# A change to a kernel

A Trainium2 kernel in Tile for eight cores. Each change is traced through the code before it is run; then its result is given, and at the end why.

## The inputs

From the reference program:

~~~python
kernel_name = 'mk_flamingo_gated_d2_seqx_r8_2fed6c'
~~~

The reference program's inputs, by name, type and shape, before any split over the cores:

~~~text
x: bfloat16 [8, 128, 256]
ctx_2048: bfloat16 [8, 128, 256]
g_xattn: bfloat16 [2]
g_ffn: bfloat16 [2]
L0_xattn_ssm_kernel: bfloat16 [16, 256]
L0_xattn_D: bfloat16 [16]
L0_ffn_w_gate: bfloat16 [256, 8]
L0_ffn_w_gate_up: bfloat16 [8, 256, 256]
L0_ffn_w_down: bfloat16 [8, 128, 256]
L0_ffn_w_sh_gate_up: bfloat16 [256, 1024]
L0_ffn_w_sh_down: bfloat16 [512, 256]
L1_ffn_w_router: bfloat16 [256, 32]
L1_ffn_corr_bias: bfloat16 [32]
L1_ffn_gate_w: bfloat16 [32, 256, 176]
L1_ffn_up_w: bfloat16 [32, 256, 176]
L1_ffn_down_w: bfloat16 [32, 176, 256]
L1_ffn_sh_gate_w: bfloat16 [256, 352]
L1_ffn_sh_up_w: bfloat16 [256, 352]
L1_ffn_sh_down_w: bfloat16 [352, 256]
~~~

## The kernel

This version passes the check below. Lines that stand in the diff are not repeated here, as marked.

~~~python
import concourse.bass as bass
import concourse.tile as tile
from concourse import mybir
from concourse.masks import make_identity
BF = mybir.dt.bfloat16
HF = mybir.dt.float16
F32 = mybir.dt.float32
F32R = mybir.dt.float32r
ALU = mybir.AluOpType
ACTF = mybir.ActivationFunctionType
AX = mybir.AxisListType
def input_shard_spec():
    b = ("core_a", "core_b", "hbm")
    return {"x": (b, None, None), "ctx_2048": (b, None, None)}
def bc(ap, axis, n):
    ap = ap.unsqueeze(axis)
    shape = list(ap.shape)
    shape[axis] = n
    return ap.to_broadcast(shape)
def kernel(tc, ins, outs):
    nc = tc.nc
    V, S, G, PE = nc.vector, nc.scalar, nc.gpsimd, nc.tensor
    out = outs[0]
    x, ctx = ins["x"], ins["ctx_2048"]
    ker, D = ins["L0_xattn_ssm_kernel"], ins["L0_xattn_D"]
    with tc.sbuf_pool(name="w", bufs=1) as W, tc.sbuf_pool(name="a", bufs=1) as A, tc.sbuf_pool(name="r", bufs=3) as R, tc.sbuf_pool(name="p4", bufs=5) as P4, tc.sbuf_pool(name="stg", bufs=4) as ST, \
            tc.psum_pool(name="ps", bufs=8) as PS, tc.tile_pool(name="dr", bufs=1, space=bass.MemoryType.DRAM) as DR, tc.manual_schedule():
        def bank(dt=F32, name="bank"):
            n = 512 if dt in (F32, F32R) else 1024
            return PS.tile([128, n], dt, name=name, tag="b")
        def warm(lhsT, rhs, n):
            junk = bank(F32, "junk")
            for _ in range(n):
                PE.matmul(junk[:, 0:rhs.free_size()], lhsT=lhsT, rhs=rhs, start=True, stop=True)
        z = A.tile([1, 128], BF, name="z")
        V.memset(z[:], 0.0)
        ctx_sb = A.tile([128, 256], BF, name="ctx_sb")
        nc.sync.dma_start(out=ctx_sb[:], in_=ctx[0])
        kr = ker[:, :]
        scr = DR.tile([1, 256], BF, name="scr")
        x_sb = A.tile([128, 256], BF, name="x_sb")
        nc.scalar.dma_start(out=x_sb[:], in_=x[0])
        wz = A.tile([128, 512], BF, name="wz")
        V.memset(wz[:], 0.0)
        eps = A.tile([128, 1], F32, name="eps")
        V.memset(eps[:], 1e-5)
        dummy = A.tile([128, 1], F32, name="dummy")
# ... lines 48 to 58 stand in the diff
        d_sb = A.tile([128, 1], BF, name="d_sb")
        da = D[:]
        nc.sync.dma_start(out=d_sb[:], in_=bass.AP(da.tensor, 0, [[1, 16], [0, 8], [1, 1]]))
        nc.sync.dma_start(out=Ff[:, 0:127], in_=bass.AP(scr[:].tensor, 1, [[1, 128], [1, 127]]))
        idb = A.tile([128, 128], BF, name="idb")
        G.memset(idb[:], 0.0)
        G.affine_select(out=idb[:], in_=idb[:], pattern=[[-1, 128]], compare_op=ALU.not_equal, fill=1.0, base=0, channel_multiplier=1)
        tri = A.tile([128, 128], BF, name="tri")
        G.memset(tri[:], 1.0)
        G.affine_select(out=tri[:], in_=tri[:], pattern=[[1, 128]], compare_op=ALU.is_ge, fill=0.0, base=-127, channel_multiplier=1)
        wg0 = W.tile([128, 2, 8], BF, name="wg0")
        nc.sync.dma_start(out=wg0[:], in_=ins["L0_ffn_w_gate"][:, :].rearrange("(p k) e -> p k e", k=2))
        sgu0 = W.tile([128, 2, 1024], BF, name="sgu0")
        nc.sync.dma_start(out=sgu0[:], in_=ins["L0_ffn_w_sh_gate_up"][:, :].rearrange("(p k) f -> p k f", k=2))
        gu0 = W.tile([128, 8, 2, 256], BF, name="gu0")
        nc.sync.dma_start(out=gu0[:].rearrange("p e k f -> p e (k f)"), in_=ins["L0_ffn_w_gate_up"][:, :, :].rearrange("e (p k) f -> p e (k f)", k=2))
        sd0 = W.tile([128, 4, 256], BF, name="sd0")
        nc.sync.dma_start(out=sd0[:], in_=ins["L0_ffn_w_sh_down"][:, :].rearrange("(b p) h -> p b h", p=128))
        wd0 = W.tile([128, 8, 256], BF, name="wd0")
        nc.sync.dma_start(out=wd0[:], in_=ins["L0_ffn_w_down"][:, :, :].rearrange("e p h -> p e h"))
        wr1 = W.tile([128, 2, 32], BF, name="wr1")
# ... lines 80 to 105 stand in the diff
        sel = A.tile([128, 8, 144], F32R, name="sel")
        selF = sel[:].rearrange("p a b -> p (a b)")
        G.memset(sel[:].bitcast(F32), 0.0)
        s0 = A.tile([128, 16], F32, name="s0")
        V.tensor_reduce(out=s0[:].rearrange("q (h j) -> q h j", h=2), in_=idb[:].rearrange("q (h i j) -> q h j i", h=2, i=8), axis=AX.X, op=ALU.add)
        Rp = A.tile([128, 8, 128], F32R, name="Rp")
        Rp3 = Rp[:].rearrange("q p (r j) -> q (p r) j", j=8)
        V.tensor_copy(Rp3[:, 0:64, :], bc(idb[:, 0:64], 2, 8))
        G.tensor_copy(Rp3[:, 64:128, :], bc(idb[:, 64:128], 2, 8))
        hs = A.tile([128, 16], F32, name="hs")
        V.tensor_reduce(out=hs[:], in_=idb[:].rearrange("q (h i) -> q h i", h=16), axis=AX.X, op=ALU.add)
        hmf = A.tile([128, 8], F32, name="hmf")
        V.tensor_reduce(out=hmf[:], in_=idb[:].rearrange("q (p r) -> q p r", p=8), axis=AX.X, op=ALU.add)
        hmb = A.tile([128, 8], BF, name="hmb")
        def relay(eng, nm, c, n=1):
            dst, src = {"gw": gw, "uw": uw}[nm][c], stage[nm, c]
            for i in range(n):
                e = slice(8 // n * i, 8 // n * (i + 1))
                o, a = dst[:, :, e, :], src[:, e, :, :].rearrange("p e k m -> p k e m")
                o, a = o.bitcast(mybir.dt.int32), a.bitcast(mybir.dt.int32)
                eng.tensor_copy(o, a)
        def ln_stats(src, table, stats=None):
            if stats is None:
                st = R.tile([128, 6], F32, name="st", tag="st")
                V.bn_stats(out=st[:], in_=src)
                stats = st[:]
            mv = R.tile([128, 2], F32, name="mv", tag="mv")
            V.bn_aggr(out=mv[:], in_=stats)
            sd = R.tile([128, 1], F32, name="sd", tag="sd")
            S.activation(out=sd[:], in_=mv[:, 1:2], func=ACTF.Sqrt, bias=eps[:, 0:1])
            if table is not None:
                S.activation(out=dummy[:], in_=eps[:], func=table)
            V.reciprocal(mv[:, 1:2], sd[:])
            return mv
        crev = A.tile([128, 2, 128], BF, name="crev")
        pst = list(ctx_sb[:].ap[0])
        for lb in range(2):
            V.tensor_copy(crev[:, lb, :], bass.AP(ctx_sb[:].tensor, ctx_sb[:].offset + lb * 128 + 127, [pst, [-1, 128]]))
        cps = bank(BF, "cps")
        for lb in range(2):
            PE.transpose(cps[:, 256 + lb * 128:256 + (lb + 1) * 128], crev[:, lb, :], idb[:])
# ... lines 147 to 152 stand in the diff
        sd = A.tile([128, 1], F32, name="sd_0")
        S.activation(out=sd[:], in_=mv[:, 1:2], func=ACTF.Sqrt, bias=eps[:, 0:1])
        warm(wz[:, 0:128], wz[:, 0:256], 6)
        q0 = A.tile([128, 256], F32R, name="q0")
        kv = A.tile([128, 2, 16, 8, 8], HF, name="kv")
        def kvmul(eng, hh, lbs=(0, 1)):
# ... lines 159 to 167 stand in the diff
            for ph in range(2):
                PE.matmul(rp[:, ph * 256:ph * 256 + 256], lhsT=Rp[:, pp * 2 + ph, :], rhs=q0[:], start=True, stop=True)
            qr[pp] = A.tile([128, 512], F32, name=f"qr{pp}")
            S.copy(out=qr[pp][:], in_=rp[:])
        ys = {}
        def ymm(pp):
            y = ys[pp] = bank(F32, "y")
            for ph in range(2):
                p = pp * 2 + ph
                for h2 in range(2):
                    h = 2 * p + h2
                    rows = slice(64 * h2, 64 * h2 + 64)
                    PE.matmul(y[rows, ph * 256:ph * 256 + 256], lhsT=kv[:, 0, h, :, :].rearrange("p i j -> p (i j)"), rhs=Ft[:, h, :], start=True, stop=False)
                    PE.matmul(y[rows, ph * 256 + 128:ph * 256 + 256], lhsT=kv[:, 1, h, :, :].rearrange("p i j -> p (i j)"), rhs=Ft[:, h, 0:128], start=False, stop=True)
        order = [1, 2, 3, 0]
        yqs = {}
        def yqmul(pp):
            yqs[pp] = R.tile([128, 512], F32R, name="yq", tag="yq")
            V.tensor_tensor(out=yqs[pp][:], in0=ys[pp][:], in1=qr[pp][:], op=ALU.mult)
        def ored(pp):
            for ph in range(2):
                p = pp * 2 + ph
                PE.matmul(o0[:, 0:256], lhsT=selF[:, p * 128:(p + 1) * 128], rhs=yqs[pp][:, ph * 256:ph * 256 + 256],
                          start=(pp == order[0] and ph == 0), stop=(pp == order[-1] and ph == 1))
        kvmul(V, 4, (0,))
        V.reciprocal(mv[:, 1:2], sd[:])
        kvmul(G, 8)
        V.tensor_scalar(out=q0[:], in0=x_sb[:], scalar1=mv[:, 0:1], scalar2=mv[:, 1:2], op0=ALU.subtract, op1=ALU.mult)
# ... lines 196 to 216 stand in the diff
            PE.transpose(cps2[:, lb * 128:(lb + 1) * 128], ctx_sb[:, lb * 128:(lb + 1) * 128], idb[:])
        S.copy(out=cT[:].rearrange("p a b -> p (a b)"), in_=cps2[:, 0:256])
# ... lines 219 to 245 stand in the diff
        mq = A.tile([128, 128], HF, name="mq")
        G.memset(mq[:], 0.0)
        G.affine_select(out=mq[:], in_=mq[:], pattern=[[-1, 128]], compare_op=ALU.is_ge, fill=-40000.0, base=0, channel_multiplier=1)
        mk = A.tile([128, 128], HF, name="mk")
        G.memset(mk[:], 0.0)
# ... lines 251 to 258 stand in the diff
        for c in range(4):
            relay(G, "gw", c)
            relay(G, "uw", c)
        def ln_T(src, nm, table, stats=None):
            mv = ln_stats(src[:], table, stats)
            xn = R.tile([128, 256], HF, name="xn", tag="xn")
            V.tensor_scalar(out=xn[:], in0=src[:], scalar1=mv[:, 0:1], scalar2=mv[:, 1:2], op0=ALU.subtract, op1=ALU.mult)
            tp = bank(HF, "tp")
            xv = xn[:].rearrange("p (a k) -> p k a", k=2)
            for k in range(2):
                PE.transpose(tp[:, k * 128:(k + 1) * 128], xv[:, k, :], idh[:])
            xT = A.tile([128, 2, 128], HF, name=nm)
            V.tensor_copy(xT[:].rearrange("p a b -> p (a b)"), tp[:, 0:256])
            return xT
        xT = ln_T(x1, "xT0", ACTF.Silu)
        lg = bank(F32, "lg")
        for k in range(2):
            PE.matmul(lg[:, 0:8], lhsT=xT[:, k, :], rhs=wg0[:, k, :], start=(k == 0), stop=(k == 1))
        def proj(dst, wsel):
            for b in range(4):
                for k in range(2):
                    PE.matmul(dst[:, b * 128:(b + 1) * 128], lhsT=wsel(b, k), rhs=xT[:, k, :], start=(k == 0), stop=(k == 1))
        gps, ups, sls = [], [], []
        def gate(unit):
            gp = bank(F32, "gp")
            e0 = (unit - 1) * 4
            proj(gp, (lambda b, k: sgu0[:, k, b * 128:(b + 1) * 128]) if unit == 0 else (lambda b, k: gu0[:, e0 + b, k, 0:128]))
            gps.append(gp)
        def up(unit):
            up_ = bank(F32, "up")
            e0 = (unit - 1) * 4
            proj(up_, (lambda b, k: sgu0[:, k, 512 + b * 128:512 + (b + 1) * 128]) if unit == 0 else (lambda b, k: gu0[:, e0 + b, k, 128:256]))
            ups.append(up_)
        def silu0(unit):
            sl_ = R.tile([128, 512], HF, name="sl", tag="sl")
            S.activation(out=sl_[:], in_=gps[unit][:], func=ACTF.Silu)
            sls.append(sl_)
        acts = [R.tile([128, 4, 128], BF, name="act", tag="act") for _ in range(3)]
        def actmul(unit):
            V.tensor_tensor(out=acts[unit][:].rearrange("p a b -> p (a b)"), in0=sls[unit][:], in1=ups[unit][:], op=ALU.mult)
        f0 = None
        def down0(unit):
            for b in range(4):
                w = sd0[:, b, :] if unit == 0 else wd0[:, (unit - 1) * 4 + b, :]
                PE.matmul(f0[:, 0:256], lhsT=acts[unit][:, b, :], rhs=w, start=(unit == 0 and b == 0), stop=(unit == 2 and b == 3))
        cbs = {}
        def comb(unit):
            cbp = bank(F32, "cbp")
            for b in range(4):
                e = (unit - 1) * 4 + b
                PE.matmul(cbp[:, b * 128:(b + 1) * 128], lhsT=idh[0:8, e:e + 1].to_broadcast([8, 128]), rhs=c0T[:], start=True, stop=True)
            cbs[unit] = R.tile([128, 512], HF, name="cbs", tag="cbs")
            S.copy(out=cbs[unit][:], in_=cbp[:])
        def slmul(unit):
            V.tensor_tensor(out=sls[unit][:], in0=sls[unit][:], in1=cbs[unit][:], op=ALU.mult)
        lgs = A.tile([128, 8], F32, name="lgs")
        m8 = A.tile([128, 8], F32, name="m8")
        df = A.tile([128, 1], F32, name="df")
        th = A.tile([128, 1], F32, name="th")
        w2 = A.tile([128, 1], F32, name="w2")
        c0a = A.tile([128, 8], F32, name="c0a")
        c0b = A.tile([128, 8], F32, name="c0b")
        c0 = A.tile([128, 8], HF, name="c0")
        c0T = A.tile([8, 128], HF, name="c0T")
        gate(0)
        V.tensor_copy(lgs[:], lg[:, 0:8])
        V.max(out=m8[:], in_=lgs[:])
        V.tensor_tensor(out=df[:], in0=m8[:, 0:1], in1=m8[:, 1:2], op=ALU.subtract)
        S.activation(out=th[:], in_=df[:], func=ACTF.Tanh, scale=0.5)
        silu0(0)
        up(0)
        gate(1)
        silu0(1)
        V.tensor_scalar(out=w2[:], in0=th[:], scalar1=-0.5, scalar2=0.5, op0=ALU.mult, op1=ALU.add)
        V.tensor_scalar(out=c0a[:], in0=lgs[:], scalar1=m8[:, 0:1], scalar2=th[:], op0=ALU.is_equal, op1=ALU.mult)
        V.tensor_scalar(out=c0b[:], in0=lgs[:], scalar1=m8[:, 1:2], scalar2=w2[:], op0=ALU.is_ge, op1=ALU.mult)
        V.tensor_tensor(out=c0[:], in0=c0a[:], in1=c0b[:], op=ALU.add)
        cp = bank(HF, "cp")
        PE.transpose(cp[0:8, 0:128], c0[:], idh[:])
        up(1)
        V.tensor_copy(c0T[:], cp[0:8, 0:128])
        actmul(0)
        comb(1)
        gate(2)
        silu0(2)
        up(2)
        comb(2)
        S.activation(out=dummy[:], in_=eps[:], func=ACTF.Sqrt)
        slmul(1)
        actmul(1)
        slmul(2)
        actmul(2)
        f0 = bank(F32, "f0")
        down0(0)
        warm(wz[:, 0:128], wz[:], 2)
        down0(1)
        warm(wz[:, 0:128], wz[:], 1)
        down0(2)
# ... lines 357 to 368 stand in the diff
        qps = bank(BF, "qps")
        for lb in range(2):
# ... lines 371 to 493 stand in the diff
        pa = A.tile([128, 8, 2], F32, name="pa")
        ga = A.tile([128, 8], F32, name="ga")
        gb = A.tile([128, 8], F32, name="gb")
        g8 = A.tile([128, 8], F32, name="g8")
        pen = A.tile([128, 8], F32, name="pen")
# ... lines 499 to 553 stand in the diff
        with tc.collective(replica_groups=[list(range(8))], shared_outs=[every[:]], sems=1) as cc:
            (recv,) = cc.sems
            cc.remote_dma_broadcast_einops(every[:], y[:], remote_sem=recv, repeat="R p f -> S p R f")
            cc.wait_inc(recv, 16, acquire=[every[:]])
        nc.sync.dma_start(out=out[:, :, :].rearrange("r p f -> p r f"), in_=every[:])
~~~

## The check

Each version is built for the chip and then run in the instruction-level simulator with its race detector on. The run must end, and the outputs must be finite and agree with the reference within bounds. A version can fail by a data race, a semaphore race, a deadlock, NaN or inf, wrong values, a read of memory that it has not written, or a refusal by the build. The simulator fills memory that was never written with NaN and refuses most reads of bytes that still belong to an earlier tile. Tile gives a tile its slot at its first write; tiles of one tag take their slots in the order in which the code first writes them, while other ready work may be reordered; a deadlock over slots is found when the kernel is built.

## Change 1, to the kernel above

~~~diff
--- before.py
+++ after.py
@@ -48,11 +48,11 @@
         S.activation(out=dummy[:], in_=eps[:], func=ACTF.Sqrt)
         Ft = A.tile([128, 16, 256], BF, name="Ft")
         Ff = Ft[:].rearrange("p h c -> p (h c)")
-        nc.sync.dma_start(out=Ff[:, 1024:2560], in_=bass.AP(kr.tensor, 1024 - 127, [[1, 128], [1, 1536]]))
+        nc.sync.dma_start(out=Ff[:, 1024:3072], in_=bass.AP(kr.tensor, 1024 - 127, [[1, 128], [1, 2048]]))
         nc.sync.dma_start(out=scr[:, 128:256], in_=kr[0:1, 0:128])
         nc.sync.dma_start(out=scr[:, 0:128], in_=z[:])
         nc.scalar.dma_start(out=Ff[:, 127:1024], in_=bass.AP(kr.tensor, 0, [[1, 128], [1, 897]]))
-        nc.sync.dma_start(out=Ff[:, 2560:4096], in_=bass.AP(kr.tensor, 2560 - 127, [[1, 128], [1, 1536]]))
+        nc.sync.dma_start(out=Ff[:, 3072:4096], in_=bass.AP(kr.tensor, 3072 - 127, [[1, 128], [1, 1024]]))
         gates = A.tile([128, 4], BF, name="gates")
         nc.sync.dma_start(out=gates[:, 0:2], in_=ins["g_xattn"][:].unsqueeze(0).to_broadcast([128, 2]))
         nc.sync.dma_start(out=gates[:, 2:4], in_=ins["g_ffn"][:].unsqueeze(0).to_broadcast([128, 2]))
@@ -80,26 +80,29 @@
         nc.sync.dma_start(out=wr1[:], in_=ins["L1_ffn_w_router"][:, :].rearrange("(p k) e -> p k e", k=2))
         cb1 = W.tile([128, 32], BF, name="cb1")
         nc.sync.dma_start(out=cb1[:], in_=ins["L1_ffn_corr_bias"][:].unsqueeze(0).to_broadcast([128, 32]))
-        sg1 = W.tile([128, 2, 352], BF, name="sg1")
-        su1 = W.tile([128, 2, 352], BF, name="su1")
-        nc.sync.dma_start(out=sg1[:], in_=ins["L1_ffn_sh_gate_w"][:, :].rearrange("(p k) f -> p k f", k=2))
-        nc.sync.dma_start(out=su1[:], in_=ins["L1_ffn_sh_up_w"][:, :].rearrange("(p k) f -> p k f", k=2))
-        sd1 = W.tile([128, 4, 256], BF, name="sd1")
-        nc.sync.dma_start(out=sd1[0:88, :, :], in_=ins["L1_ffn_sh_down_w"][:, :].rearrange("(p j) h -> p j h", j=4))
+        sg1 = W.tile([128, 2, 354], BF, name="sg1")
+        su1 = W.tile([128, 2, 354], BF, name="su1")
+        for t_, w_ in ((sg1, "gate"), (su1, "up")):
+            G.memset(t_[:, :, 352:354], 0.0)
+            nc.sync.dma_start(out=t_[:, :, 0:352], in_=ins[f"L1_ffn_sh_{w_}_w"][:, :].rearrange("(p k) f -> p k f", k=2))
+        sd1 = W.tile([128, 3, 256], BF, name="sd1")
+        shd = ins["L1_ffn_sh_down_w"]
+        nc.sync.dma_start(out=sd1[0:117, :, :], in_=shd[0:351, :].rearrange("(p j) h -> p j h", j=3))
+        nc.sync.dma_start(out=sd1[117:118, 0, :], in_=shd[351:352, :])
+        ctxs = A.tile([128, 128], BF, name="ctxs")
+        nc.sync.dma_start(out=ctxs[64:128, :], in_=ctx[0, 0:64, 128:256])
         gw, uw, dw, stage = [], [], [], {}
         dflat = ins["L1_ffn_down_w"][:, :, :].rearrange("e m h -> (e m) h")
         for c in range(4):
-            g_t = W.tile([128, 2, 8, 176], BF, name=f"gw{c}")
-            stage["gw", c] = ST.tile([128, 8, 2, 176], BF, name="stg", tag="stg")
-            nc.sync.dma_start(out=stage["gw", c][:].rearrange("p e k m -> p e (k m)"),
-                              in_=ins["L1_ffn_gate_w"][8 * c:8 * c + 8, :, :].rearrange("e (p k) m -> p e (k m)", k=2))
-            u_t = W.tile([128, 2, 8, 176], BF, name=f"uw{c}")
-            stage["uw", c] = ST.tile([128, 8, 2, 176], BF, name="stg", tag="stg")
-            nc.sync.dma_start(out=stage["uw", c][:].rearrange("p e k m -> p e (k m)"),
-                              in_=ins["L1_ffn_up_w"][8 * c:8 * c + 8, :, :].rearrange("e (p k) m -> p e (k m)", k=2))
+            for nm, lst, w_ in (("gw", gw, "gate"), ("uw", uw, "up")):
+                lst.append(W.tile([128, 2, 8, 176], BF, name=f"{nm}{c}"))
+                stage[nm, c] = ST.tile([128, 8, 2, 176], BF, name="stg", tag="stg")
+                nc.sync.dma_start(out=stage[nm, c][:].rearrange("p e k m -> p e (k m)"),
+                                  in_=ins[f"L1_ffn_{w_}_w"][8 * c:8 * c + 8, :, :].rearrange("e (p k) m -> p e (k m)", k=2))
+        for c in range(4):
             d_t = W.tile([128, 11, 256], BF, name=f"dw{c}")
             nc.sync.dma_start(out=d_t[:], in_=dflat[1408 * c:1408 * c + 1408, :].rearrange("(p j) h -> p j h", j=11))
-            gw.append(g_t); uw.append(u_t); dw.append(d_t)
+            dw.append(d_t)
         warm(wz[:, 0:128], wz[:, 0:256], 9)
         idh = A.tile([128, 128], HF, name="idh")
         V.tensor_copy(idh[:], idb[:])
@@ -147,6 +150,7 @@
         cTr = A.tile([128, 2, 128], BF, name="cTr")
         S.copy(out=cTr[:].rearrange("p a b -> p (a b)"), in_=cps[:, 256:512])
         st = A.tile([128, 6], F32, name="st0")
+        V.tensor_copy(sel[:, :, 0:16], bc(s0[:], 1, 8))
         V.bn_stats(out=st[:], in_=x_sb[:])
         mv = A.tile([128, 2], F32, name="mv0")
         V.bn_aggr(out=mv[:], in_=st[:])
@@ -159,9 +163,9 @@
             for lb in lbs:
                 cc = cTr[:, lb, :].rearrange("p (h i) -> p h i", h=16)[:, hh:hh + 4, :]
                 eng.tensor_tensor(out=kv[:, lb, hh:hh + 4, :, :], in0=bc(cc, 3, 8), in1=bc(cc, 2, 8), op=ALU.mult)
-        def trimul(pp):
+        def trimul(eng, pp):
             sl = Ft[:, 4 * pp:4 * pp + 4, 0:128]
-            V.tensor_tensor(out=sl, in0=sl, in1=bc(tri[:], 1, 4), op=ALU.mult)
+            eng.tensor_tensor(out=sl, in0=sl, in1=bc(tri[:], 1, 4), op=ALU.mult)
         qr = {}
         def qrep(pp):
             rp = bank(F32, "rp")
@@ -196,21 +200,25 @@
         qrep(1)
         qrep(2)
         kvmul(V, 4, (1,))
-        trimul(1)
+        trimul(V, 1)
         ymm(1)
         kvmul(V, 12)
-        trimul(2)
+        kvmul(G, 0)
+        trimul(V, 2)
         ymm(2)
         qrep(3)
         qrep(0)
-        V.tensor_copy(sel[:, :, 0:16], bc(s0[:], 1, 8))
         yqmul(1)
-        kvmul(G, 0)
+        trimul(G, 3)
+        trimul(G, 0)
         kq = A.tile([128, 256], F32R, name="kq")
         G.tensor_tensor(out=kq[:], in0=q0[:].bitcast(F32), in1=ctx_sb[:], op=ALU.mult)
         bd = A.tile([128, 128], F32R, name="bd")
         G.tensor_scalar(out=bd[:].rearrange("p (h i) -> p h i", h=16), in0=bc(hs[:], 2, 8), scalar1=d_sb[:, 0:1], scalar2=None, op0=ALU.mult)
+        idr = A.tile([128, 128], F32R, name="idr")
+        G.tensor_copy(idr[:], idb[:])
         G.tensor_copy(hmb[:], hmf[:])
+        ymm(3)
         cT = A.tile([128, 2, 128], BF, name="cT")
         cps2 = bank(BF, "cps2")
         for lb in range(2):
@@ -219,27 +227,23 @@
         tg = A.tile([128, 4], F32, name="tg")
         S.activation(out=tg[:], in_=gates[:], func=ACTF.Tanh)
         S.activation(out=dummy[:], in_=eps[:], func=ACTF.Sqrt)
-        trimul(3)
-        ymm(3)
         yqmul(2)
         o0 = bank(F32, "o0")
         ored(1)
-        trimul(0)
         ymm(0)
         ored(2)
         dps = bank(F32, "dps")
         PE.matmul(dps[:, 0:256], lhsT=bd[:], rhs=kq[:], start=True, stop=True)
         yqmul(3)
         ored(3)
+        t1 = A.tile([128, 256], F32R, name="t1")
+        V.tensor_tensor(out=t1[:], in0=dps[:, 0:256], in1=ctx_sb[:], op=ALU.mult)
+        PE.matmul(o0[:, 0:256], lhsT=idr[:], rhs=t1[:], start=False, stop=False)
         yqmul(0)
         ored(0)
-        t1 = A.tile([128, 256], F32, name="t1")
-        V.tensor_tensor(out=t1[:], in0=dps[:, 0:256], in1=ctx_sb[:], op=ALU.mult)
-        xd = A.tile([128, 256], F32, name="xd")
-        V.scalar_tensor_tensor(out=xd[:], in0=t1[:], scalar=tg[:, 0:1], in1=x_sb[:], op0=ALU.mult, op1=ALU.add)
-        warm(selF[:, 0:128], yqs[0][:], 5)
+        warm(selF[:, 0:128], yqs[0][:], 4)
         x1 = A.tile([128, 256], F32, name="x1")
-        V.scalar_tensor_tensor(out=x1[:], in0=o0[:, 0:256], scalar=tg[:, 0:1], in1=xd[:], op0=ALU.mult, op1=ALU.add)
+        V.scalar_tensor_tensor(out=x1[:], in0=o0[:, 0:256], scalar=tg[:, 0:1], in1=x_sb[:], op0=ALU.mult, op1=ALU.add)
         vaug = A.tile([128, 16, 17], BF, name="vaug")
         G.memset(vaug[:, :, 16:17], 1.0)
         G.tensor_copy(vaug[:, :, 0:16], ctx_sb[:].rearrange("p (h d) -> p h d", h=16))
@@ -251,8 +255,15 @@
         G.affine_select(out=mk[:], in_=mk[:], pattern=[[1, 128]], compare_op=ALU.is_ge, fill=-40000.0, base=0, channel_multiplier=-1)
         esel = A.tile([32, 4, 128], HF, name="esel")
         G.tensor_copy(esel[:].rearrange("e c (g m) -> e (c g) m", m=16), bc(idh[0:32, 0:32], 2, 16))
-        mT = A.tile([128, 2, 128], BF, name="mT")
-        G.memset(mT[:], 0.0)
+        vlo = A.tile([128, 8, 17], BF, name="vlo")
+        G.memset(vlo[:, :, 16:17], 1.0)
+        G.tensor_copy(vlo[0:64, :, 0:16], ctx_sb[0:64, 0:128].rearrange("p (h d) -> p h d", h=8))
+        G.tensor_copy(vlo[64:128, :, 0:16], ctxs[64:128, :].rearrange("p (h d) -> p h d", h=8))
+        idd = A.tile([128, 2, 2, 64], HF, name="idd")
+        G.tensor_copy(idd[:], bc(idh[:].rearrange("p (a c) -> p a c", a=2), 2, 2))
+        mT = [A.tile([128, 128], BF, name=f"mT{i}") for i in range(2)]
+        for m_ in mT:
+            G.memset(m_[:], 0.0)
         kbd = A.tile([128, 2, 8, 128], BF, name="kbd")
         for lb in range(2):
             G.tensor_tensor(out=kbd[:, lb, :, :], in0=bc(cT[:, lb, :], 1, 8), in1=bc(hmb[:], 2, 128), op=ALU.mult)
@@ -357,12 +368,15 @@
         x2 = A.tile([128, 256], F32, name="x2")
         V.scalar_tensor_tensor(out=x2[:], in0=f0[:, 0:256], scalar=tg[:, 2:3], in1=x1[:], op0=ALU.mult, op1=ALU.add)
         af = acts[2][:].rearrange("p a b -> p (a b)")
-        warm(af[:, 0:128], af, 4)
-        sqs = []
-        for g in range(4):
-            sq = bank(F32, "sq")
-            PE.matmul(sq[:], lhsT=idh[:], rhs=bc(mq[:], 1, 4), start=True, stop=False)
-            sqs.append(sq)
+        warm(af[:, 0:128], af, 3)
+        sq1 = bank(F32, "sq1")
+        PE.matmul(sq1[:], lhsT=idd[:, 0, :, :].rearrange("p a b -> p (a b)"), rhs=bc(mq[:, 0:64], 1, 8), start=True, stop=False, skip_group_check=True)
+        sq2 = []
+        for lb in range(2):
+            sq2.append(bank(F32, "sq2"))
+            PE.matmul(sq2[lb][:], lhsT=idd[:, 1, :, :].rearrange("p a b -> p (a b)"), rhs=bc(mq[:], 1, 4), start=True, stop=False, skip_group_check=True)
+        sk1 = bank(F32, "sk1")
+        PE.matmul(sk1[:], lhsT=idd[:, 0, :, :].rearrange("p a b -> p (a b)"), rhs=bc(mk[:, 0:64], 1, 8), start=True, stop=False, skip_group_check=True)
         mv = ln_stats(x2[:], ACTF.Exp)
         qn = A.tile([128, 256], BF, name="qn")
         V.tensor_scalar(out=qn[:], in0=x2[:], scalar1=mv[:, 0:1], scalar2=mv[:, 1:2], op0=ALU.subtract, op1=ALU.mult)
@@ -371,123 +385,127 @@
             PE.transpose(qps[:, lb * 128:(lb + 1) * 128], qn[:, lb * 128:(lb + 1) * 128], idb[:])
         qT = A.tile([128, 2, 128], BF, name="qT")
         V.tensor_copy(qT[:].rearrange("p a b -> p (a b)"), qps[:, 0:256])
-        nm = A.tile([128, 16], BF, name="nm")
-        for g in range(4):
-            lb = g // 2
-            PE.matmul(sqs[g][:], lhsT=qT[:, lb, :], rhs=kbd[:, lb, (g % 2) * 4:(g % 2) * 4 + 4, :], start=False, stop=True)
-        sks = {}
-        def scores(g):
-            lb = g // 2
-            sk = sks[g] = bank(F32, "sk")
-            PE.matmul(sk[:], lhsT=idh[:], rhs=bc(mk[:], 1, 4), start=True, stop=False, skip_group_check=True)
-            for hh in range(4):
-                PE.matmul(sk[:, hh * 128:(hh + 1) * 128], lhsT=kbd[:, lb, (4 * g + hh) % 8, :], rhs=qT[:, lb, :], start=False, stop=False, skip_group_check=True)
-        def negmax(g):
+        HR = [slice(0, 64), slice(64, 128)]
+        nm1 = A.tile([128, 8], BF, name="nm1")
+        nm2 = A.tile([128, 8], BF, name="nm2")
+        def negmax(o, src, n):
             with nc.allow_low_precision("the row maximum may be rounded to bf16"):
-                V.tensor_reduce(out=nm[:, 4 * g:4 * g + 4], in_=sqs[g][:].rearrange("p (a b) -> p a b", a=4), axis=AX.X, op=ALU.max, negate=True)
-        mpss = {}
-        def mtr(lb):
-            mpss[lb] = bank(BF, "mps")
-            PE.transpose(mpss[lb][0:8, 0:128], nm[:, 8 * lb:8 * lb + 8], idb[:])
-        def mev(lb):
-            V.tensor_copy(mT[0:8, lb, :], mpss[lb][0:8, 0:128])
-        pTs = {}
-        def expo(g):
-            lb = g // 2
-            for hh in range(4):
-                hr = (4 * g + hh) % 8
-                PE.matmul(sks[g][:, hh * 128:(hh + 1) * 128], lhsT=idb[:, hr:hr + 1].to_broadcast([128, 128]), rhs=mT[:, lb, :], start=False, stop=True, skip_group_check=True)
-            pTs[g] = R.tile([128, 4, 128], BF, name="pT", tag="pT")
-            S.activation(out=pTs[g][:].rearrange("p a b -> p (a b)"), in_=sks[g][:], func=ACTF.Exp, scale=0.25)
-        def pvmm(g):
-            for hh in range(4):
-                h = 4 * g + hh
-                PE.matmul(pvs[g // 2][:, (h % 8) * 17:(h % 8 + 1) * 17], lhsT=pTs[g][:, hh, :], rhs=vaug[:, h, :], start=True, stop=True)
+                V.tensor_reduce(out=o, in_=src[:].rearrange("p (a b) -> p a b", a=n), axis=AX.X, op=ALU.max, negate=True)
+        for lb in range(2):
+            PE.matmul(sq1[HR[lb], :], lhsT=qT[:, lb, 0:64], rhs=kbd[:, lb, :, 0:64], start=False, stop=True, skip_group_check=True)
+        negmax(nm1[:], sq1, 8)
+        for lb in range(2):
+            for gr in range(2):
+                PE.matmul(sq2[lb][HR[gr], :], lhsT=qT[:, lb, 64:128], rhs=kbd[:, lb, 4 * gr:4 * gr + 4, :], start=False, stop=True, skip_group_check=True)
+        negmax(nm2[:, 0:4], sq2[0], 4)
+        for lb in range(2):
+            for h in range(8):
+                PE.matmul(sk1[HR[lb], h * 64:(h + 1) * 64], lhsT=kbd[:, lb, h, 0:64], rhs=qT[:, lb, 0:64], start=False, stop=False, skip_group_check=True)
+        def mtr(half, nm):
+            mps = bank(BF, "mps")
+            PE.transpose(mps[0:8, 0:128], nm[:], idb[:])
+            V.tensor_copy(mT[half][0:8, :], mps[0:8, 0:128])
+        mtr(0, nm1)
+        negmax(nm2[:, 4:8], sq2[1], 4)
+        sk2 = []
+        for lb in range(2):
+            sk2.append(bank(F32, "sk2"))
+            PE.matmul(sk2[lb][:], lhsT=idh[:], rhs=bc(mk[:, 64:128], 1, 8), start=True, stop=False, skip_group_check=True)
+        for lb in range(2):
+            for h in range(8):
+                PE.matmul(sk1[HR[lb], h * 64:(h + 1) * 64], lhsT=idb[:, h:h + 1].to_broadcast([128, 64]), rhs=mT[0][:, HR[lb]], start=False, stop=True, skip_group_check=True)
+        pT1 = A.tile([128, 8, 64], BF, name="pT1")
+        S.activation(out=pT1[:].rearrange("p a b -> p (a b)"), in_=sk1[:], func=ACTF.Exp, scale=0.25)
+        for lb in range(2):
+            for h in range(8):
+                PE.matmul(sk2[lb][:, h * 64:(h + 1) * 64], lhsT=kbd[:, lb, h, :], rhs=qT[:, lb, 64:128], start=False, stop=False, skip_group_check=True)
+        mtr(1, nm2)
+        pvs = [bank(F32, "pv0"), None]
+        for lb in range(2):
+            for h in range(8):
+                g = 8 * lb + h
+                PE.matmul(pvs[0][0:64, g * 17:(g + 1) * 17], lhsT=pT1[HR[lb], h, :], rhs=vlo[HR[lb], h, :], start=True, stop=True, skip_group_check=True)
+        pT2 = []
+        for lb in range(2):
+            for h in range(8):
+                r = lb * 4 + h % 4
+                PE.matmul(sk2[lb][:, h * 64:(h + 1) * 64], lhsT=idb[:, r:r + 1].to_broadcast([128, 128]), rhs=mT[1][:, HR[h // 4]], start=False, stop=True, skip_group_check=True)
+            pT2.append(A.tile([128, 8, 64], BF, name=f"pT2{lb}"))
+            S.activation(out=pT2[lb][:].rearrange("p a b -> p (a b)"), in_=sk2[lb][:], func=ACTF.Exp, scale=0.25)
+        S.activation(out=dummy[:], in_=eps[:], func=ACTF.Sqrt)
         x3 = A.tile([128, 256], F32, name="x3")
         rs = A.tile([128, 16], F32, name="rs")
-        st3 = A.tile([128, 2, 6], F32, name="st3")
-        def fin(half):
-            pv3 = pvs[half][:, 0:136].rearrange("p (h d) -> p h d", h=8)
-            c = slice(128 * half, 128 * half + 128)
-            r_ = rs[:, 8 * half:8 * half + 8]
-            V.reciprocal(r_, pv3[:, :, 16])
-            V.tensor_tensor(out=x3[:, c].rearrange("p (h d) -> p h d", h=8), in0=pv3[:, :, 0:16], in1=bc(r_, 2, 16), op=ALU.mult)
-            V.scalar_tensor_tensor(out=x3[:, c], in0=x3[:, c], scalar=tg[:, 1:2], in1=x2[:, c], op0=ALU.mult, op1=ALU.add)
-            V.bn_stats(out=st3[:, half, :], in_=x3[:, c])
-        pvs = {}
-        negmax(0)
-        negmax(1)
-        negmax(2)
-        scores(0)
-        mtr(0)
-        mev(0)
-        negmax(3)
-        scores(1)
-        expo(0)
-        expo(1)
-        scores(2)
-        scores(3)
-        mtr(1)
-        mev(1)
-        expo(2)
-        expo(3)
-        pvs[0] = bank(F32, "pv")
-        pvmm(0)
-        pvmm(1)
-        fin(0)
-        pvs[1] = bank(F32, "pv")
-        pvmm(2)
-        pvmm(3)
-        S.activation(out=dummy[:], in_=eps[:], func=ACTF.Sqrt)
-        pf = pTs[3][:].rearrange("p a b -> p (a b)")
-        warm(pf[:, 0:128], pf, 8)
-        fin(1)
-        yT = ln_T(x3, "xT1", ACTF.Silu, st3[:])
-        rl = bank(F32, "rl")
-        for k in range(2):
-            PE.matmul(rl[:, 0:32], lhsT=yT[:, k, :], rhs=wr1[:, k, :], start=(k == 0), stop=(k == 1))
+        def fin_a(half):
+            P = HR[half]
+            pv3 = pvs[half][P, 0:272].rearrange("p (h d) -> p h d", h=16)
+            V.reciprocal(rs[P, :], pv3[:, :, 16])
+            V.tensor_tensor(out=x3[P, :].rearrange("p (h d) -> p h d", h=16), in0=pv3[:, :, 0:16], in1=bc(rs[P, :], 2, 16), op=ALU.mult)
+        def fin_b(half):
+            P = HR[half]
+            V.scalar_tensor_tensor(out=x3[P, :], in0=x3[P, :], scalar=tg[P, 1:2], in1=x2[P, :], op0=ALU.mult, op1=ALU.add)
+        st3 = [A.tile([128, 6], F32, name=f"st3{i}") for i in range(2)]
+        mv3 = [A.tile([128, 2], F32, name=f"mv3{i}") for i in range(2)]
+        sd3 = A.tile([128, 1], F32, name="sd3")
+        def stats3(half):
+            P = HR[half]
+            V.bn_stats(out=st3[half][P, :], in_=x3[P, :])
+            V.bn_aggr(out=mv3[half][P, :], in_=st3[half][P, :])
+        xn3, tp3, yT = {}, {}, {}
+        def norm3(half):
+            P = HR[half]
+            m_ = mv3[half]
+            xn3[half] = R.tile([128, 256], HF, name="xn", tag="xn")
+            V.tensor_scalar(out=xn3[half][P, :], in0=x3[P, :], scalar1=m_[P, 0:1], scalar2=m_[P, 1:2], op0=ALU.subtract, op1=ALU.mult)
+        def trans3(half):
+            P = HR[half]
+            tp3[half] = bank(HF, "tp")
+            xv = xn3[half][P, :].rearrange("p (a k) -> p k a", k=2)
+            for k in range(2):
+                PE.transpose(tp3[half][:, k * 64:(k + 1) * 64], xv[:, k, :], idh[P, P])
+        def evac3(half):
+            yT[half] = A.tile([128, 2, 64], HF, name=f"yT{half}")
+            V.tensor_copy(yT[half][:].rearrange("p a b -> p (a b)"), tp3[half][:, 0:128])
         blocks = [(c, j) for c in range(4) for j in range(11)]
-        units = [blocks[4 * n:4 * n + 4] for n in range(11)]
-        pend, prods, fin_ = {}, {}, {}
-        def wsel(t, c, j, k):
+        units = [blocks[8 * n:8 * n + 8] for n in range(6)]
+        units.append([(-1, j) for j in range(3)])
+        SHU = 6
+        rows = [128] * 6 + [118]
+        act = [A.tile([128, len(u), 128], BF, name=f"actU{n}") for n, u in enumerate(units)]
+        pend = {}
+        def wsel(t, ts, c, j, k):
+            if c < 0:
+                return ts[:, k, :].rearrange("p (m j) -> p m j", j=3)[:, :, j]
             return t[c][:, k, :, :].rearrange("p e (m j) -> p (e m) j", j=11)[:, :, j]
-        def gu(n):
+        def gu(half, n):
             gp, up_ = bank(F32, "gp"), bank(F32, "up")
             for t, w, ws in ((gp, gw, sg1), (up_, uw, su1)):
-                for i in range(4):
+                for i, (c, j) in enumerate(units[n]):
                     for k in range(2):
-                        if n < 0:
-                            lhsT, rows = ws[:, k, :].rearrange("p (m j) -> p m j", j=4)[:, :, i], 88
-                        else:
-                            lhsT, rows = wsel(w, *units[n][i], k), 128
-                        PE.matmul(t[0:rows, i * 128:(i + 1) * 128], lhsT=lhsT, rhs=yT[:, k, :], start=(k == 0), stop=(k == 1))
-            pend[n] = (gp, up_)
-        def silu(n):
-            gp, up_ = pend[n]
-            rows = 88 if n < 0 else 128
+                        PE.matmul(t[0:rows[n], i * 64:(i + 1) * 64], lhsT=wsel(w, ws, c, j, k), rhs=yT[half][:, k, :], start=(k == 0), stop=(k == 1))
+            w_ = 64 * len(units[n])
             s_ = R.tile([128, 512], BF, name="s1", tag="s1")
-            S.activation(out=s_[0:rows, :], in_=gp[0:rows, :], func=ACTF.Silu)
-            pend[n] = (s_, up_)
-        def prod(n):
-            s_, up_ = pend[n]
-            rows = 88 if n < 0 else 128
-            prods[n] = P4.tile([128, 4, 128], BF, name="prod", tag="prod")
-            V.tensor_tensor(out=prods[n][0:rows].rearrange("p a b -> p (a b)"), in0=s_[0:rows, :], in1=up_[0:rows, :], op=ALU.mult)
-        def route(n):
+            S.activation(out=s_[0:rows[n], 0:w_], in_=gp[0:rows[n], 0:w_], func=ACTF.Silu)
+            pend[half, n] = (s_, up_)
+        def prod(half, n):
+            s_, up_ = pend.pop((half, n))
+            r_, w_ = rows[n], 64 * len(units[n])
+            V.tensor_tensor(out=act[n][0:r_, :, HR[half]], in0=s_[0:r_, 0:w_].rearrange("p (a b) -> p a b", b=64),
+                            in1=up_[0:r_, 0:w_].rearrange("p (a b) -> p a b", b=64), op=ALU.mult)
+        def route(half, n):
             i = 0
-            while i < 4:
-                c, j0 = units[n][i]
+            while i < len(units[n]):
+                c = units[n][i][0]
                 m = sum(1 for (cc, _) in units[n] if cc == c)
-                V.tensor_tensor(out=prods[n][:, i:i + m, :], in0=prods[n][:, i:i + m, :], in1=bc(cbS[:, c, :], 1, m), op=ALU.mult)
+                a_ = act[n][:, i:i + m, HR[half]]
+                V.tensor_tensor(out=a_, in0=a_, in1=bc(cbS[half][:, c, :], 1, m), op=ALU.mult)
                 i += m
+        nd = [0]
         def down(n):
-            for i in range(4):
-                if n < 0:
-                    lhsT, w = prods[n][0:88, i, :], sd1[0:88, i, :]
-                else:
-                    c, j = units[n][i]
-                    lhsT, w = prods[n][:, i, :], dw[c][:, j, :]
-                PE.matmul(fo[:, 0:256], lhsT=lhsT, rhs=w, start=(n < 0 and i == 0), stop=(n == 10 and i == 3))
+            for i, (c, j) in enumerate(units[n]):
+                r_ = 128 if c >= 0 else (118 if j == 0 else 117)
+                w = sd1[0:r_, j, :] if c < 0 else dw[c][:, j, :]
+                PE.matmul(fo[:, 0:256], lhsT=act[n][0:r_, i, :], rhs=w, start=(nd[0] == 0), stop=(nd[0] == 46))
+                nd[0] += 1
         sc = A.tile([128, 32], F32, name="sc")
         sf = A.tile([128, 32], F32, name="sf")
         pm = A.tile([128, 8, 2], F32, name="pm")
@@ -499,55 +517,136 @@
         mk_ = A.tile([128, 32], F32, name="msk")
         e8 = A.tile([128, 8], F32, name="e8")
         cmb = A.tile([128, 32], HF, name="cmb")
-        cmT = A.tile([32, 128], HF, name="cmT")
-        cbS = A.tile([128, 4, 128], HF, name="cbS")
-        S.activation(out=sc[:], in_=rl[:, 0:32], func=ACTF.Tanh, scale=0.5)
-        V.tensor_scalar(out=sc[:], in0=sc[:], scalar1=0.5, scalar2=0.5, op0=ALU.mult, op1=ALU.add)
-        V.tensor_tensor(out=sf[:], in0=sc[:], in1=cb1[:], op=ALU.add)
-        s4 = sf[:].rearrange("p (g a b) -> p g a b", g=8, a=2)
-        V.tensor_tensor(out=pm[:], in0=s4[:, :, :, 0], in1=s4[:, :, :, 1], op=ALU.max)
-        V.tensor_tensor(out=pa[:], in0=s4[:, :, :, 0], in1=s4[:, :, :, 1], op=ALU.add)
-        gu(-1)
-        silu(-1)
-        gu(0)
-        silu(0)
-        V.tensor_tensor(out=ga[:], in0=pm[:, :, 0], in1=pm[:, :, 1], op=ALU.add)
-        V.tensor_tensor(out=gb[:], in0=pa[:, :, 0], in1=pa[:, :, 1], op=ALU.max)
-        V.tensor_tensor(out=ga[:], in0=ga[:], in1=gb[:], op=ALU.max)
-        V.max(out=g8[:], in_=ga[:])
-        prod(-1)
-        V.tensor_scalar(out=pen[:], in0=ga[:], scalar1=g8[:, 3:4], scalar2=-1e30, op0=ALU.is_lt, op1=ALU.mult)
-        V.tensor_tensor(out=mk_[:].rearrange("p (g a) -> p g a", g=8), in0=sf[:].rearrange("p (g a) -> p g a", g=8), in1=bc(pen[:], 2, 4), op=ALU.add)
-        gu(1)
-        silu(1)
-        V.max(out=e8[:], in_=mk_[:])
-        V.scalar_tensor_tensor(out=cmb[:], in0=mk_[:], scalar=e8[:, 5:6], in1=sc[:], op0=ALU.is_ge, op1=ALU.mult)
-        prod(0)
+        cmT, cbS, rls = {}, {}, {}
+        def logits(half):
+            P = HR[half]
+            rls[half] = bank(F32, "rl")
+            for k in range(2):
+                PE.matmul(rls[half][P, 0:32], lhsT=yT[half][:, k, :], rhs=wr1[:, k, :], start=(k == 0), stop=(k == 1))
+            S.activation(out=sc[P, :], in_=rls[half][P, 0:32], func=ACTF.Tanh, scale=0.5)
+        def route_a(half):
+            P = HR[half]
+            V.tensor_scalar(out=sc[P, :], in0=sc[P, :], scalar1=0.5, scalar2=0.5, op0=ALU.mult, op1=ALU.add)
+            V.tensor_tensor(out=sf[P, :], in0=sc[P, :], in1=cb1[P, :], op=ALU.add)
+            s4 = sf[P, :].rearrange("p (g a b) -> p g a b", g=8, a=2)
+            V.tensor_tensor(out=pm[P], in0=s4[:, :, :, 0], in1=s4[:, :, :, 1], op=ALU.max)
+            V.tensor_tensor(out=pa[P], in0=s4[:, :, :, 0], in1=s4[:, :, :, 1], op=ALU.add)
+            V.tensor_tensor(out=ga[P, :], in0=pm[P, :, 0], in1=pm[P, :, 1], op=ALU.add)
+            V.tensor_tensor(out=gb[P, :], in0=pa[P, :, 0], in1=pa[P, :, 1], op=ALU.max)
+            V.tensor_tensor(out=ga[P, :], in0=ga[P, :], in1=gb[P, :], op=ALU.max)
+            V.max(out=g8[P, :], in_=ga[P, :])
+        def route_b(half):
+            P = HR[half]
+            V.tensor_scalar(out=pen[P, :], in0=ga[P, :], scalar1=g8[P, 3:4], scalar2=-1e30, op0=ALU.is_lt, op1=ALU.mult)
+            V.tensor_tensor(out=mk_[P, :].rearrange("p (g a) -> p g a", g=8), in0=sf[P, :].rearrange("p (g a) -> p g a", g=8), in1=bc(pen[P, :], 2, 4), op=ALU.add)
+            V.max(out=e8[P, :], in_=mk_[P, :])
+            V.scalar_tensor_tensor(out=cmb[P, :], in0=mk_[P, :], scalar=e8[P, 5:6], in1=sc[P, :], op0=ALU.is_ge, op1=ALU.mult)
+        def route_c(half):
+            P = HR[half]
+            cmp = bank(HF, "cmp")
+            PE.transpose(cmp[0:32, 0:64], cmb[P, :], idh[P, P])
+            cmT[half] = A.tile([32, 64], HF, name=f"cmT{half}")
+            S.copy(out=cmT[half][:], in_=cmp[0:32, 0:64])
+        def route_d(half):
+            cbp = bank(F32, "cbp1")
+            for c in range(4):
+                PE.matmul(cbp[:, c * 64:(c + 1) * 64], lhsT=esel[:, c, :], rhs=cmT[half][:], start=True, stop=True)
+            cbS[half] = A.tile([128, 4, 64], HF, name=f"cbS{half}")
+            S.copy(out=cbS[half][:].rearrange("p a b -> p (a b)"), in_=cbp[:, 0:256])
+        fin_a(0)
+        fin_b(0)
+        stats3(0)
+        S.activation(out=sd3[HR[0], :], in_=mv3[0][HR[0], 1:2], func=ACTF.Sqrt, bias=eps[HR[0], 0:1])
+        S.activation(out=dummy[:], in_=eps[:], func=ACTF.Silu)
+        pvs[1] = bank(F32, "pv1")
+        for lb in range(2):
+            for h in range(8):
+                g = 8 * lb + h
+                PE.matmul(pvs[1][64:128, g * 17:(g + 1) * 17], lhsT=pT2[lb][:, h, :], rhs=vaug[:, g, :], start=True, stop=True, skip_group_check=True)
+        pf = pT2[0][:].rearrange("p a b -> p (a b)")
+        warm(pf[:, 0:128], pf, 4)
+        fin_a(1)
+        V.reciprocal(mv3[0][HR[0], 1:2], sd3[HR[0], :])
+        norm3(0)
+        trans3(0)
+        fin_b(1)
+        evac3(0)
+        logits(0)
+        gu(0, SHU)
+        stats3(1)
+        gu(0, 0)
+        route_a(0)
+        prod(0, SHU)
+        route_b(0)
+        gu(0, 1)
+        route_c(0)
+        prod(0, 0)
+        P = HR[1]
+        I32 = mybir.dt.int32
+        vv = A.tile([128, 1], F32, name="vv")
+        vh = A.tile([128, 1], F32, name="vh")
+        rt = A.tile([128, 1], F32, name="rt")
+        nb = A.tile([128, 1], F32, name="nb")
+        V.tensor_scalar(out=vv[P, :], in0=mv3[1][P, 1:2], scalar1=1e-5, scalar2=None, op0=ALU.add)
+        V.tensor_scalar(out=vh[P, :], in0=vv[P, :], scalar1=-0.5, scalar2=None, op0=ALU.mult)
+        V.tensor_scalar(out=rt[P, :].bitcast(I32), in0=vv[P, :].bitcast(I32), scalar1=1, scalar2=None, op0=ALU.logical_shift_right)
+        V.tensor_scalar(out=rt[P, :].bitcast(I32), in0=rt[P, :].bitcast(I32), scalar1=-1.0, scalar2=float(0x5f3759df), op0=ALU.mult, op1=ALU.add)
+        for it in range(3):
+            V.scalar_tensor_tensor(out=nb[P, :], in0=rt[P, :], scalar=vh[P, :], in1=rt[P, :], op0=ALU.mult, op1=ALU.mult)
+            o_ = rt[P, :] if it < 2 else mv3[1][P, 1:2]
+            V.scalar_tensor_tensor(out=o_, in0=nb[P, :], scalar=1.5, in1=rt[P, :], op0=ALU.add, op1=ALU.mult)
+        norm3(1)
+        route_d(0)
+        gu(0, 2)
+        prod(0, 1)
+        trans3(1)
+        evac3(1)
+        logits(1)
+        gu(0, 3)
+        route(0, 0)
+        route_a(1)
+        prod(0, 2)
+        route_b(1)
+        route(0, 1)
+        route_c(1)
+        gu(0, 4)
+        route_d(1)
+        prod(0, 3)
+        route(0, 2)
+        gu(0, 5)
+        prod(0, 4)
+        route(0, 3)
+        gu(1, SHU)
+        prod(0, 5)
+        route(0, 4)
+        gu(1, 0)
+        prod(1, SHU)
+        route(0, 5)
         fo = bank(F32, "fo")
-        down(-1)
-        cmp = bank(HF, "cmp")
-        PE.transpose(cmp[0:32, 0:128], cmb[:], idh[:])
-        S.copy(out=cmT[:], in_=cmp[0:32, 0:128])
-        gu(2)
-        cbp = bank(F32, "cbp1")
-        for c in range(4):
-            PE.matmul(cbp[:, c * 128:(c + 1) * 128], lhsT=esel[:, c, :], rhs=cmT[:], start=True, stop=True)
-        S.copy(out=cbS[:].rearrange("p a b -> p (a b)"), in_=cbp[:])
-        prod(1)
-        route(0)
-        silu(2)
-        route(1)
-        for n in range(3, 11):
-            gu(n)
-            silu(n)
-            prod(n - 1)
-            route(n - 1)
-            down(n - 3)
-        prod(10)
-        route(10)
-        down(8)
-        down(9)
-        down(10)
+        gu(1, 1)
+        prod(1, 0)
+        route(1, 0)
+        down(SHU)
+        gu(1, 2)
+        prod(1, 1)
+        route(1, 1)
+        down(0)
+        gu(1, 3)
+        prod(1, 2)
+        route(1, 2)
+        down(1)
+        gu(1, 4)
+        prod(1, 3)
+        route(1, 3)
+        down(2)
+        gu(1, 5)
+        prod(1, 4)
+        route(1, 4)
+        prod(1, 5)
+        route(1, 5)
+        down(3)
+        down(4)
+        down(5)
         y = A.tile([128, 256], BF, name="yout")
         V.scalar_tensor_tensor(out=y[:], in0=fo[:, 0:256], scalar=tg[:, 3:4], in1=x3[:], op0=ALU.mult, op1=ALU.add)
         every = A.tile([128, 8, 256], BF, name="every")
~~~

### Trace

1. The diff, in order.
 - Ft loads are resplit at column 3072.
 - sg1/su1 widen to 354 columns with a memset tail, sd1 becomes [128,3,256], and ctxs is new. Stage DMAs run before all dw DMAs.
 - The sel copy moves up. trimul takes an engine, and groups 3 and 0 go to G.
 - idr and an F32R t1 feed o0.
 - vlo, idd and two mT tiles are new.
 - Attention becomes sq1, sq2, sk1, sk2, pT1, pT2, pv0 and pv1.
 - Layer 1 runs in two query halves, with seven units, act tiles of up to [128,8,128], a Newton rsqrt, and new routing and down orders.

2. Ft. `Ff[:, 1024:3072]` takes 2048 elements from offset 897, so the last index is 897+127+2047=3071. The second load starts at 2945 and ends at 2945+127+1023=4095. Columns 1024 to 4095 are covered once, and the sources stay inside 4096 columns.

3. Shared weights. With j=3, 354 columns give m=0..117; m=117 names columns 351, 352, 353. `G.memset(t_[:, :, 352:354], 0.0)` writes the last two. For sd1, rows 0..350 fill 117 partitions by 3, and row 351 lands at `sd1[117:118, 0, :]`. down reads 118 rows for j=0 and 117 otherwise, so unwritten slots at partition 117 are not read.

4. Can the sync queue stall on the stage slots? There are eight stg tiles over four slots, so the fifth DMA (gw2) waits for relay gw0 on G. The G work before the relays includes vlo, which needs ctxs; that DMA stands ahead of the stage loop. Relays run gw0, uw0, gw1, uw1 and so on, the allocation order. dw loads stand behind and are needed only by down. No cycle is found.

5. State-space hunk. ymm(3) reads Ft after `trimul(G, 3)` and kv heads 12..15 after `kvmul(V, 12)`. ymm(0) follows `kvmul(G, 0)` and `trimul(G, 0)`. The group in o0 runs ored(1) with start, ored(2), ored(3), idr@t1 with False/False, then ored(0) with stop. The old xd equals t1*tg+x, and the new x1 multiplies the sum by tg: the same value. The sel copy still follows G's memset and s0.

6. Space, added in bytes per partition. W: 32+4096+8192+2048+4096+128+64+2880 (sg1, su1 padded)+1536+45056+22528 = 90656. ST: 4*5632=22528. R: yq 6144, sl/act/cbs/s1 12288, xn 1536, small ones 288: 20256. A: about 72250 of larger tiles (Ft 8192, qr 8192, actU 13056, sel 4608, Rp, kv, kbd, every 4096 each, and the rest) plus about 2600 of small ones: 74850. P4 has no tile left. The total is about 208290, against about 208 KiB. The printed tiles fit with some 4.4 KiB to spare.

7. Masks and maxima. idd[:,0] is the identity of rows 0..63 twice, so sq1 row lb*64+q gets mq row q; idd[:,1] does rows 64..127. nm1 transposed puts head h at row h and lb*64+q in columns, read as `mT[0][:, HR[lb]]` with selector h. nm2 puts lb*4+h%4 in rows and group h//4 in halves; the code reads r=lb*4+h%4 and `HR[h // 4]`. Indices agree. The start matmul on each score bank covers all 128 partitions and 512 columns, so the later adds find bits set.

8. First-half PV, which is new:
`PE.matmul(pvs[0][0:64, g * 17:(g + 1) * 17], lhsT=pT1[HR[lb], h, :], rhs=vlo[HR[lb], h, :], start=True, stop=True, skip_group_check=True)`
 - For lb=0, h=0 the operands start at partition 0 with K=64 and write pv0[0:64, 0:17].
 - For lb=0, h=7 they write columns 119:136, still from row tile 0.
 - For lb=1, h=0 the operands start at partition 64 and write pv0[0:64, 136:153], from row tile 64.
 - For lb=1, h=7 they write columns 255:272.
 The tile positions are (0,0) and (64,0): two row tiles and one column tile. Both write quadrants 0 and 1 of one 2 KiB bank.

9. Does anything order h=7 of lb=0 against h=0 of lb=1? Columns are disjoint, both are on PE, and no instruction of another engine stands between. Queue order remains. The Trainium skill's PSUM page states that different row tiles may not access one bank at the same time, that software must synchronise them, and that writes from two row tiles of one tiling mode into one bank × quadrant raise PSUM_COLLISION. Its TensorE page gives starts about 4 ns apart for matmuls on distinct row groups. So queue order does not separate the writes, and this pair of PE matmuls gets no semaphore from Tile. Both are 17 columns, above the four-column threshold measured for the error.

10. Do the other half-array matmuls share the fault? sq1, sq2 and sk1 use K=128 with output halves 0:64 and 64:128, which are column tiles in disjoint quadrants. pv1 has K=128. trans3(1) and route_c(1) use row tile 64 alone, each into its own bank. down uses K of 117, 118 or 128 from partition 0, one full-height row tile. Only pv0 mixes row tiles.

11. Layer 1 slots. s1 has three bufs: SHU and 0 are live, prod(0,SHU) precedes a third need beyond 1, and later two or three live at most. PSUM holds up tiles, one gp, tp, rl or cmp, and fo: below eight. down(n) follows both halves' route; nd runs 0..46 for 44+3 matmuls, with start at the first and stop at the last.

12. Newton step. rt is (i>>1) negated plus the magic number in fp32; rounding there costs only low bits of a seed. Three rounds of y*(1.5-0.5*v*y*y) follow. Every operand is on P=64:128, so no two SBUF inputs start in different quadrants. Values stay finite.

13. Weighing: indices, slots, weights, space and arithmetic close. The open fault is pv0, where two row tiles write the same bank and quadrants with nothing between but PE queue order. It arises at the lb=0 to lb=1 turn on every run. The remaining doubt is whether the checker models concurrency between row tiles on one engine. The forecast is a PSUM bank conflict in the first-half PV matmuls.

Verdict before the run: it fails with a data race (chance of passing: 40 in 100).

### Result

The version failed with a data race.

~~~text
concourse.bass_interp.WorkerRaceCondition: Worker process crashed during simulation: 1 (exit code 1), 2 (exit code 1), 3 (exit code 1), 4 (exit code 1), 5 (exit code 1), 6 (exit code 1), 7 (exit code 1), 8 (exit code 1)
Worker 1 raised bass_rust.PsumBankConflict: PSUM bank conflict (core 0): PE WRITE(pv0_643) and the earlier PE WRITE(pv0_643) both use PSUM bank 5, partitions 0-31, and nothing orders them: the earlier instruction is PE instruction #426 and engine PE is only synchronized with PE instructions through #376. PSUM collision: two Tensor Engine matmuls from different row tiles (stationary operands at SBUF partitions 0 and 64, tiling mode 64x64) write the same PSUM bank quadrant (partitions 0-63 and 0-63) without ordering. The PE array runs different row tiles of one tiling mode concurrently; on trn2  [cut]
Prior Instruction I-651 :  PE Matmult out=[dt.float32@pv0_643_set+119:[[512, 64], [1, 17]]] in=[dt.bfloat16@vlo_383_set+119:[[136, 64], [1, 17]], dt.bfloat16@pT1_622_set+448:[[512, 64], [1, 64]]] start_tensor_calc=True stop_tensor_calc=True tile_size=(64, 64) tile_position=(0, 0) ldweights=False  layer=timed_kernel
Current Instruction I-652 :  PE Matmult out=[dt.float32@pv0_643_set+136:[[512, 64], [1, 17]]] in=[dt.bfloat16@vlo_383_set+8704:[[136, 64], [1, 17]], dt.bfloat16@pT1_622_set+32768:[[512, 64], [1, 64]]] start_tensor_calc=True stop_tensor_calc=True tile_size=(64, 64) tile_position=(64, 0) ldweights=False  layer=timed_kernel
Prior Instruction Traceback:
File "kernel.py", line 427, in kernel
PE.matmul(pvs[0][0:64, g * 17:(g + 1) * 17], lhsT=pT1[HR[lb], h, :], rhs=vlo[HR[lb], h, :], start=True, stop=True, skip_group_check=True)
~~~

## Trying a fix

Steps 8 to 10 found it: I-651 writes pv0 columns 119:136 from row tile (0, 0), I-652 writes 136:153 from (64, 0), both in bank 5, ordered only by PE's queue. The repair tried gives each row tile its own bank, with fin_a reading both; the message is cut after "on trn2".

~~~diff
--- before.py
+++ after.py
@@ -421,9 +421,8 @@
                 PE.matmul(sk2[lb][:, h * 64:(h + 1) * 64], lhsT=kbd[:, lb, h, :], rhs=qT[:, lb, 64:128], start=False, stop=False, skip_group_check=True)
         mtr(1, nm2)
-        pvs = [bank(F32, "pv0"), None]
+        pvs = [[bank(F32, "pv0a"), bank(F32, "pv0b")], None]
         for lb in range(2):
             for h in range(8):
-                g = 8 * lb + h
-                PE.matmul(pvs[0][0:64, g * 17:(g + 1) * 17], lhsT=pT1[HR[lb], h, :], rhs=vlo[HR[lb], h, :], start=True, stop=True, skip_group_check=True)
+                PE.matmul(pvs[0][lb][0:64, h * 17:(h + 1) * 17], lhsT=pT1[HR[lb], h, :], rhs=vlo[HR[lb], h, :], start=True, stop=True, skip_group_check=True)
         pT2 = []
         for lb in range(2):
@@ -438,7 +437,10 @@
         def fin_a(half):
             P = HR[half]
-            pv3 = pvs[half][P, 0:272].rearrange("p (h d) -> p h d", h=16)
-            V.reciprocal(rs[P, :], pv3[:, :, 16])
-            V.tensor_tensor(out=x3[P, :].rearrange("p (h d) -> p h d", h=16), in0=pv3[:, :, 0:16], in1=bc(rs[P, :], 2, 16), op=ALU.mult)
+            n = 16 // len(pvs[half])
+            for i, pv in enumerate(pvs[half]):
+                pv3 = pv[P, 0:17 * n].rearrange("p (h d) -> p h d", h=n)
+                r_ = rs[P, n * i:n * i + n]
+                V.reciprocal(r_, pv3[:, :, 16])
+                V.tensor_tensor(out=x3[P, 16 * n * i:16 * n * (i + 1)].rearrange("p (h d) -> p h d", h=n), in0=pv3[:, :, 0:16], in1=bc(r_, 2, 16), op=ALU.mult)
         def fin_b(half):
             P = HR[half]
@@ -559,9 +561,9 @@
         S.activation(out=sd3[HR[0], :], in_=mv3[0][HR[0], 1:2], func=ACTF.Sqrt, bias=eps[HR[0], 0:1])
         S.activation(out=dummy[:], in_=eps[:], func=ACTF.Silu)
-        pvs[1] = bank(F32, "pv1")
+        pvs[1] = [bank(F32, "pv1")]
         for lb in range(2):
             for h in range(8):
                 g = 8 * lb + h
-                PE.matmul(pvs[1][64:128, g * 17:(g + 1) * 17], lhsT=pT2[lb][:, h, :], rhs=vaug[:, g, :], start=True, stop=True, skip_group_check=True)
+                PE.matmul(pvs[1][0][64:128, g * 17:(g + 1) * 17], lhsT=pT2[lb][:, h, :], rhs=vaug[:, g, :], start=True, stop=True, skip_group_check=True)
         pf = pT2[0][:].rearrange("p a b -> p (a b)")
         warm(pf[:, 0:128], pf, 4)
~~~

Row tiles 0 and 64 now write pv0a and pv0b, two live tiles in different banks. Each holds eight heads in columns 0:136, and fin_a fills both halves of rs and x3. One more PSUM tile is live beside sk2's two, well below eight, and SBUF is unchanged. The remaining risk is a later fault that the early stop hid, in the Newton seed's integer arithmetic or the half-wise routing. Chance of passing: 80 in 100.

The patched version passed the check.

The run confirms that separate banks for the two row tiles remove the conflict, and the check finds no later fault; it shows nothing of a chip, where the patched version was not run. The patch cures the fault and adds no wait between the row tiles. It gives up pv0's single bank: one more PSUM tile is live, and fin_a(0) takes two reciprocals and two multiplies instead of one each. The printed code shows no other place to mend.

## Why change 1 failed

The rule comes from the message and equally from the Trainium skill's PSUM page: matmuls from different row tiles of one tiling mode may not write one bank quadrant without ordering, even in disjoint columns. Before the change, `pvmm` took all 128 partitions of `pTs[g][:, hh, :]`, so there was one row tile.

A chip would be harmed too: the same page reports error 1004 for such pairs at four or more fp32 columns, and here there are 17. This kernel on a chip: not run.

The trace in hindsight. Steps 8 to 10 decided it and hold. The result settles the doubt left in step 13: the checker does treat row tiles of one engine as concurrent.

Step 6 gives `actU` as 13056 bytes, which is false, without bearing on the forecast: `blocks` has 44 entries, so the sixth unit holds four, and with the three shared blocks the tiles take 47*256 = 12032. The excess of 1024 only makes the total too large. Step 6 also rests partly on an estimate ("about 72250", "about 2600"), since it does not list every tile; its W, ST and R sums recount. The step 11 PSUM tally is also loose, though the patched version keeps those layer 1 lines and passed.

To carry over. When a change makes matmuls contract over only part of the 128 partitions, check whether operands in different row tiles of one tiling mode (starting at partitions 0 and 64 here) write the same PSUM bank and quadrant with no ordering beyond the PE queue; disjoint columns and queue order do not separate them.
